# A change to a kernel

A Trainium2 kernel in raw Bass. Each change is traced through the code before it is run; then its result is given, and at the end why.

## The inputs

The reference program's inputs, by name, type and shape:

~~~text
x: float32 [1, 1024, 128]
ctx_1024: float32 [1, 6404, 128]
L0_attn_W_in: float32 [512, 128]
L0_attn_W_conv: float32 [256, 1, 4]
L0_attn_W_xproj: float32 [40, 256]
L0_attn_W_dt: float32 [256, 8]
L0_attn_b_dt: float32 [256]
L0_attn_A_log: float32 [256, 16]
L0_attn_D: float32 [256]
L0_attn_W_out: float32 [128, 256]
L0_xattn_w_q: float32 [128, 128]
L0_xattn_w_kv: float32 [128, 16]
L0_xattn_w_concat: float32 [128, 128]
L0_ffn_sW1: float32 [1, 128, 512]
L0_ffn_sb1: float32 [1, 512]
L0_ffn_sW2: float32 [1, 512, 128]
L0_ffn_sb2: float32 [1, 128]
L0_ffn_rW1: float32 [15, 128, 256]
L0_ffn_rb1: float32 [15, 256]
L0_ffn_rW2: float32 [15, 256, 128]
L0_ffn_rb2: float32 [15, 128]
L0_ffn_gW: float32 [128, 15]
L0_ffn_gb: float32 [15]
L1_attn_w_qkv: float32 [128, 384]
L1_attn_b_qkv: float32 [384]
L1_attn_a_q: float32 [8, 16]
L1_attn_b_q: float32 [16, 8]
L1_attn_a_v: float32 [8, 16]
L1_attn_b_v: float32 [16, 8]
L1_attn_w_proj: float32 [128, 128]
L1_attn_b_proj: float32 [128]
L1_xattn_Wk: float32 [128, 128]
L1_xattn_Wv: float32 [128, 128]
L1_xattn_bv: float32 [128]
L1_xattn_Wq: float32 [128, 128]
L1_xattn_bq: float32 [128]
L1_xattn_Wo: float32 [128, 128]
L1_xattn_bo: float32 [128]
L1_ffn_Wg: float32 [8, 128]
L1_ffn_W1: float32 [8, 256, 128]
L1_ffn_b1: float32 [8, 256]
L1_ffn_W2: float32 [8, 256, 128]
L1_ffn_b2: float32 [8, 256]
L1_ffn_W3: float32 [8, 128, 256]
L1_ffn_b3: float32 [8, 128]
~~~

## The kernel

This version passes the check below. Parts that the changes do not touch are left out, as marked.

~~~python
from contextlib import ExitStack
import concourse.bass as bass
from concourse import mybir
F32 = mybir.dt.float32
BF16 = mybir.dt.bfloat16
F32R = mybir.dt.float32r
ALU = mybir.AluOpType
ACT = mybir.ActivationFunctionType
AX = mybir.AxisListType
P = 128
D = 128
T = 1024
NT = T // P
HALF = 512
H = 16
HD = D // H
CTX = 6404
NCH = -(-CTX // P)
TAIL = CTX - (NCH - 1) * P
EPS = 1e-5
RAISED, PLAIN_OF_PAIR = 7, 11
DIFF_AT = NCH * P
# ... lines 23 to 25 left out
def due(count):
    return not (isinstance(count, int) and count <= 0)
# ... lines 28 to 47 left out
def load_and_constants(k):
# ... lines 49 to 64 left out
    with nc.Block() as block:
        @block.gpsimd
        def _(pool):
# ... lines 68 to 72 left out
        def _(dve):
# ... lines 74 to 86 left out
class Norm:
# ... lines 88 to 111 left out
    def root(self, act):
# ... lines 113 to 116 left out
        if self.store_to is None:
            for h in range(2):
                act.wait_ge(k.turned_ready, 2 * self.n + h + 1)
                nc.scalar.copy(k.x_T[:, h * HALF:(h + 1) * HALF], self.turned[:, h * HALF:(h + 1) * HALF])
    def turn(self, pe, awake=3):
        k, nc = self.k, self.k.nc
        for _ in range(awake if self.store_to is None else 0):
# ... lines 124 to 137 left out
def residual_norm(k, tag, branch, added=False, store=None, turned=None, awake=0, res=None):
    nc = k.nc
    with ExitStack() as tmp:
# ... lines 141 to 143 left out
        with nc.Block() as block:
            @block.vector
            def _(dve):
# ... lines 147 to 155 left out
            def _(act):
                norm.root(act)
            @block.tensor
            def _(pe):
                norm.turn(pe, awake)
            @block.sync
            def _(sp):
                norm.store(sp)
def lay_out(k):
    k.key1_T = k.sb("key1_T", [P, CTX])
    k.val1 = k.sb("val1", [P, NCH, D])
# ... lines 167 to 171 left out
    k.key_stack = k.sb("key_stack", [SPAN2, NCH * P + HALF], F32R, k.layer0)
# ... lines 173 to 175 left out
    k.val_ones = k.sb("val_ones", [P, NCH, 32], F32, k.layer0)
# ... lines 177 to 224 left out
class ContextKeys:
    CUT = 26
    RANGES = [(c0, min(HALF, CTX - c0)) for c0 in range(0, CTX, HALF)]
# ... lines 228 to 243 left out
    def bank(self, r):
        return self.banks[:, self.BANK[r], 0:self.span(r)[1]]
# ... lines 246 to 273 left out
    def make(self, pe, r):
        nc, k = self.k.nc, self.k
        if r == self.DIFF:
            pe.wait_ge(self.k_done, self.AFTER[r])
            (a0, n), (b0, _) = self.RANGES[RAISED], self.RANGES[PLAIN_OF_PAIR]
            nc.tensor.matmul(self.bank(r), k.wk_rep[:], k.ctx_T[:, a0:a0 + n], start=True, stop=False)
            nc.tensor.matmul(self.bank(r), k.wk_neg[:], k.ctx_T[:, b0:b0 + n], start=False, stop=True).then_inc(self.k_made, 1)
# ... lines 281 to 289 left out
        nc.tensor.matmul(self.bank(r), k.wk_rep[:], k.ctx_T[:, c0:c0 + n], start=True, stop=True).then_inc(self.k_made, 1)
    def high_on_act(self, act, r):
        act.wait_ge(self.k_made, r + 1)
        self.k.nc.scalar.activation(self.columns(r), self.bank(r), ACT.Identity, bias=self.k.shift_one[:]).then_inc(self.k_high, 1)
    def high_on_dve(self, dve, r):
        dve.wait_ge(self.k_made, r + 1)
        self.k.nc.vector.tensor_scalar(self.columns(r), self.bank(r), self.k.shift_one[:], None, ALU.add).then_inc(self.k_high, 1)
    def halve(self, dve, r):
        dve.wait_ge(self.k_high, r + 1)
        self.k.nc.vector.scalar_tensor_tensor(out=self.columns(r), in0=self.columns(r).bitcast(F32), scalar=self.k.half_sel[:],
                                              in1=self.bank(r), op0=ALU.mult, op1=ALU.add).then_inc(self.k_done, 1)
    def prepare(self, dve, link):
        nc, k, full = self.k.nc, self.k, NCH - 1
# ... lines 303 to 305 left out
def mamba(k):
    nc, d = k.nc, k.dram
    DI, NS, DR, KC = 2 * D, 16, D // 16, 4
    ROWS = DR + 2 * NS
    LOADS = 6
    GROUPS, SLOTS = 2, NS // 2
    DEPTH = 3
    ctx = ExitStack()
    with ctx:
# ... lines 315 to 362 left out
        def half(x, h):
            return x[:, h * HALF:(h + 1) * HALF]
        def spread(pe, n, s):
# ... lines 366 to 368 left out
            for h in range(2):
                ins = nc.tensor.matmul(half(drive[s], h), ones[lo:lo + 2, :], b_rows[lo:lo + 2, n % SLOTS, h * HALF:(h + 1) * HALF],
                                       start=True, stop=True)
            ins.then_inc(b_ready, 1)
        def add_read(pe, n, s):
# ... lines 374 to 377 left out
            for h in range(2):
                ins = nc.tensor.matmul(half(y[s], h), k.ident[:], read[:, s, h * HALF:(h + 1) * HALF], start=False, stop=True,
# ... lines 380 to 387 left out
        with nc.Block() as block:
            @block.sync
            def _(sp):
# ... lines 391 to 408 left out
                for i, made in ((0, dbc_high), (1, dbc_low)):
                    sp.wait_ge(made, 1)
                    for g in range(GROUPS):
                        first = DR + g * SLOTS
                        sp.dma_start(b_rows[32 * g + i:32 * g + i + 1, :, :].bitcast(F32), dbc_half[i][first:first + SLOTS, :].bitcast(F32)).then_inc(b_moved, 16)
# ... lines 414 to 423 left out
            def _(pool):
# ... lines 425 to 437 left out
            def _(pe):
                pe.wait_ge(in_loaded, 32)
                for c in range(4):
                    for h in range(2):
                        ins = nc.tensor.matmul(half(xz[c], h), w_in[:, c * P:(c + 1) * P], half(k.x_T, h), start=True, stop=True)
# ... lines 443 to 450 left out
                for h in range(2):
                    for s in range(2):
                        ins = nc.tensor.matmul(half(xz[1], h)[0:ROWS, :], w_x[:, s, :], xc[:, s, h * HALF:(h + 1) * HALF],
# ... lines 454 to 458 left out
                for s in range(2):
                    for h in range(2):
                        ins = nc.tensor.matmul(half(xz[2 + s], h), w_dt[:, s * P:(s + 1) * P], dbc[0:DR, h * HALF:(h + 1) * HALF],
# ... lines 462 to 473 left out
                for s in range(2):
                    for h in range(2):
                        nc.tensor.matmul(half(y[s], h), diag[:, s, :], xc[:, s, h * HALF:(h + 1) * HALF], start=True, stop=True,
                                         skip_group_check=True)
                for n in range(NS):
                    for s in range(2):
                        if n + 1 < NS:
                            spread(pe, n + 1, s)
                        elif s == 0:
# ... lines 483 to 497 left out
            def _(act):
# ... lines 499 to 502 left out
                for s in range(2):
                    act.wait_ge(xz_ready, s + 1)
                    nc.scalar.copy(xpad[:, s, PAD:PAD + T], xz[s]).then_inc(xpad_ready, 1)
# ... lines 506 to 517 left out
                nc.scalar.copy(dbc_half[0], dbc).then_inc(dbc_high, 1)
# ... lines 519 to 536 left out
            def _(dve):
# ... lines 538 to 599 left out
def context_attention(k):
    nc = k.nc
    HB = H // 2
    BLK = HB * P
    NB = NT * H // HB
    HALF_P = P // 2
    QUART = BLK // 4
    JOBS = BLK // HALF
    RANGES = [(c0, min(HALF, CTX - c0)) for c0 in range(0, CTX, HALF)]
    NR = len(RANGES)
    TILES = HB * NR
    USED = HB * (NR - 1)
    PLACES = 4
    ctx = ExitStack()
    with ctx:
        q_stack = k.sb("q_stack", [P, NT, BLK], F32R, ctx)
        gathered = k.sb("gathered", [P, NB, QUART], F32, ctx)
        w_out = k.params.x0_w_concat
        with ExitStack() as tmp:
            probs = k.sb("probs", [P, 3, BLK], F32, tmp)
            partial = k.sb("max_partial", [P, 2, HB, NR - 1], F32, tmp)
            raised = k.sb("max_raised", [P, 2, HALF], F32, tmp)
            raise_done = k.sem("max_raise_done")
            neg = k.sb("neg_max", [P, HB], F32, tmp)
            part2 = k.sb("neg_part", [P, 2, HB, 2], F32R, tmp)
            q_first = k.sb("q_first", [P, BLK], F32R, tmp)
            score_ps = k.ps("score_ps", [P, 3, HALF], tmp)
            max_ps = k.ps("max_ps", [P, PLACES, HALF], tmp)
            acc_ps = k.ps("acc_ps", [P, HALF], tmp)
            q_made, q_high, q_minus, q_done = k.sem("q_made"), k.sem("q_high"), k.sem("q_minus_high"), k.sem("q_done")
            first_ready = k.sem("q_first_ready")
            shift_ready = {"A": k.sem("shift_a_ready"), "B": k.sem("shift_b_ready")}
            tile_ready, tile_used, parts_ready, shift_turned = (k.sem("max_ready"), k.sem("max_used"),
                                                                k.sem("neg_parts_ready"), k.sem("shift_turned"))
            score_ready, exp_done, pv_done, acc_used = (k.sem("score_ready"), k.sem("exp_done"), k.sem("pv_done"),
                                                        k.sem("acc_used"))
            job_ready, job_copied = k.sem("layer1_job_ready"), k.sem("layer1_job_copied")
            v_ready, v_taken = k.sem("ctx_v_ready"), k.sem("ctx_v_taken")
            EXPS = NCH * JOBS
            FINISH = ("turned", "recip", "merged", "back", "copied", "projected", "added")
            finished = k.sem("xattn0_tile_step")
            fin_recip = k.sb("xattn0_recip", [P, 4, 4], F32, tmp)
            fin_merged = k.wk_rep
            fin_merged_T = k.sb("xattn0_merged_T", [D, P], F32, tmp)
            res = k.sb("xattn0_res", [P, NT, D], F32, tmp)
            norm = Norm(k, "norm1", tmp, res, max_ps[:, 2:4, :].rearrange("p b n -> p (b n)"))
            TURNED_AT = {8 + 13 * t: t for t in range(NT - 1)}
            BACK_AT = {12 + 13 * t: t for t in range(NT - 1)}
            PROJECTED_AT = {16 + 13 * t: t for t in range(NT - 1)}
            key_jobs = [(c0, min(HALF, CTX - c0)) for c0 in range(0, CTX, HALF)]
            val_jobs = [(c, min(4, NCH - 1 - c)) for c in range(0, NCH - 1, 4)] + [(NCH - 1, 1)]
            KEYS = len(key_jobs)
# ... lines 652 to 683 stand in the diff
                return slice(lo, lo + HALF_P)
            def bank(item):
                return max_ps[:, place[item] % PLACES, :]
            def free_place(pe, item):
# ... lines 688 to 696 stand in the diff
                else:
                    pe.wait_ge(tile_used, used(blk, what))
            def pair(blk, u):
                return blk * HB + u // NR
            def used(blk, u):
                return blk * USED + u // NR * (NR - 1) + u % NR + (u % NR < RAISED)
            def max_tile(pe, blk, u):
                h, (c0, n) = u // NR, RANGES[u % NR] if u % NR != RAISED else (DIFF_AT, HALF)
                if blk == 0:
                    queries, keys = q_first[:, h * P:(h + 1) * P], k.key_stack[:, c0:c0 + n]
                else:
                    queries, keys = q_stack[rows(blk), blk // 2, h * P:(h + 1) * P], k.key_stack[rows(blk), c0:c0 + n]
                nc.tensor.matmul(bank((blk, u))[:, 0:n], queries, keys, start=True, stop=True).then_inc(tile_ready, 1)
            def turn_shift(pe, blk, half):
                first_head = 0 if half == "A" else 4
                pe.wait_ge(parts_ready, 2 * blk + (1 if half == "A" else 2))
                for h in range(4):
                    ins = nc.tensor.transpose(bank((blk, half))[0:2, h * P:(h + 1) * P],
                                              part2[:, blk % 2, first_head + h, :].bitcast(F32), k.ident[:])
# ... lines 716 to 724 stand in the diff
            def take_shift(eng, copy, blk, half):
                eng.wait_ge(shift_turned, 2 * blk + (1 if half == "A" else 2))
                lo = HALF_P * (blk % 2) + TERMS
                cols = slice(0, HALF) if half == "A" else slice(HALF, BLK)
                copy(q_stack[lo:lo + 2, blk // 2, cols], bank((blk, half))[0:2, :]).then_inc(shift_ready[half], 1)
            def q_bank(i):
                if i < HB:
                    return score_ps[:, i % 4, :] if i % 4 < 3 else acc_ps[:]
                return score_ps[:, 0, :]
            def q_rows(i):
                h, half = i % HB, i // HB
                return q_stack[:, 4 * half:4 * half + 4, h * P:(h + 1) * P]
            def make_queries(pe, i):
                if i >= 4:
                    pe.wait_ge(q_done, i - 3 if i < HB else i)
                half = i // HB
                nc.tensor.matmul(q_bank(i), k.wq_rep[:, i % HB, :], k.x_T[:, half * HALF:(half + 1) * HALF], start=True,
                                 stop=True).then_inc(q_made, 1)
            def subtract_high(pe, i):
                pe.wait_ge(q_high, i + 1)
                nc.tensor.matmul(q_bank(i), k.minus_low[:], q_rows(i), start=False, stop=True,
                                 skip_group_check=True).then_inc(q_minus, 1)
            def copy_queries(act, i, ready, done):
                act.wait_ge(ready, i + 1)
                nc.scalar.copy(q_rows(i), q_bank(i).rearrange("p (t c) -> p t c", t=4)).then_inc(done, 1)
            def job_bank(i):
                return acc_ps[:] if i % 2 else score_ps[:, 2, :]
            v_ps = score_ps[:, 1, 0:NCH * HD].rearrange("p (c e) -> p c e", e=HD)
            def value(pe, c):
                n = P if c < NCH - 1 else TAIL
                ins = nc.tensor.matmul(v_ps[0:n, c, :], k.ctx_T[:, c * P:c * P + n], k.w_kv[:, HD:2 * HD], start=True,
                                       stop=True)
                if c == NCH - 1:
                    ins.then_inc(v_ready, 1)
            def take_values(act):
                act.wait_ge(v_ready, 1)
                nc.scalar.copy(k.val_ones[:, 0:NCH - 1, 0:HD], v_ps[:, 0:NCH - 1, :])
                nc.scalar.copy(k.val_ones[0:TAIL, NCH - 1, 0:HD], v_ps[0:TAIL, NCH - 1, :]).then_inc(v_taken, 1)
            def layer1_job(pe, i, to):
                if i < KEYS:
                    c0, cols = key_jobs[i]
                    ins = nc.tensor.matmul(to[:, 0:cols], k.wk1[:], k.ctx_T[:, c0:c0 + cols], start=True, stop=True)
                else:
                    c, m = val_jobs[i - KEYS]
                    n = P if c < NCH - 1 else TAIL
                    for j in range(m):
                        ins = nc.tensor.matmul(to[0:n, j * D:(j + 1) * D], k.ctx_T[:, (c + j) * P:(c + j) * P + n],
                                               k.wv1[:], start=True, stop=True)
                ins.then_inc(job_ready, 1)
            def first_job(pe, i):
                if i >= 2:
                    pe.wait_ge(job_copied, i - 1)
                layer1_job(pe, i, job_bank(i))
            def copy_job(act, i, src):
                act.wait_ge(job_ready, i + 1)
                if i < KEYS:
                    c0, cols = key_jobs[i]
                    ins = nc.scalar.copy(k.key1_T[:, c0:c0 + cols], src[:, 0:cols])
                else:
                    c, m = val_jobs[i - KEYS]
                    n = P if c < NCH - 1 else TAIL
                    ins = nc.scalar.copy(k.val1[0:n, c:c + m, :], src[0:n, 0:m * D].rearrange("p (j e) -> p j e", j=m))
                ins.then_inc(job_copied, 1)
# ... lines 788 to 791 left out
            def jobs_at(u):
                if u < FIRST_JOB:
                    return range(0)
                of = TILES - FIRST_JOB
                early = EARLY_JOBS - HELD
                return range(early * (u - FIRST_JOB) // of, early * (u + 1 - FIRST_JOB) // of)
            held_jobs = range(EARLY_JOBS - HELD, EARLY_JOBS)
            VALUE_AT = {FIRST_JOB + 1 + 3 * c // 2: c for c in range(NCH)}
            def weigh(pe, blk, v):
                if v == 0 and blk > 0:
                    pe.wait_ge(acc_used, blk)
                pe.wait_ge(exp_done, blk * EXPS + JOBS * (v + 1))
                for q in range(4):
                    ins = nc.tensor.matmul(acc_ps[32 * q:32 * q + 32, 0:QUART], k.val_ones[:, v, :],
                                           probs[:, v % 3, q * QUART:(q + 1) * QUART], start=(v == 0), stop=(v == NCH - 1))
                ins.then_inc(pv_done, 1)
            def score(pe, blk, e):
                c, j = divmod(e, JOBS)
                if c == 0:
                    pe.wait_ge(shift_ready["AB"[j]], blk + 1)
                if not (blk == 0 and e < 3):
                    pe.wait_ge(exp_done, blk * EXPS + e - 2)
                nc.tensor.matmul(score_ps[:, e % 3, :], k.key_stack[rows(blk), c * P:(c + 1) * P],
                                 q_stack[rows(blk), blk // 2, j * HALF:(j + 1) * HALF], start=True,
                                 stop=True).then_inc(score_ready, 1)
            def fin(t, step):
                return len(FINISH) * t + FINISH.index(step) + 1
            def turn_heads(pe, t):
                pe.wait_ge(acc_used, 2 * t + 2)
                if t > 0:
                    pe.wait_ge(finished, fin(t - 1, "added"))
                for i in range(4):
                    ins = nc.tensor.transpose(max_ps[:, 0, i * P:(i + 1) * P], gathered[:, 2 * t + i // 2, i % 2 * P:(i % 2 + 1) * P],
                                              k.ident[:])
                ins.then_inc(finished, 1)
            def turn_back(pe, t):
                pe.wait_ge(finished, fin(t, "merged"))
                nc.tensor.transpose(max_ps[:, 1, 0:P], fin_merged[:], k.ident[:]).then_inc(finished, 1)
            def project(pe, t):
                pe.wait_ge(finished, fin(t, "copied"))
                nc.tensor.matmul(max_ps[:, 1, P:2 * P], fin_merged_T[:], w_out[:], start=True, stop=True).then_inc(finished, 1)
            def finish_tile(dve, t):
                dve.wait_ge(finished, fin(t, "turned"))
                sums = max_ps[:, 0, :].rearrange("p (i q r) -> p i q r", i=4, q=4)
                nc.vector.reciprocal(fin_recip[:], sums[:, :, :, HD]).then_inc(finished, 1)
                dve.wait_ge(finished, fin(t, "recip"))
                for a in range(2):
                    dst = fin_merged[:].rearrange("p (a q s e) -> p a s q e", a=2, q=4, s=2)[:, a]
                    ins = nc.vector.tensor_tensor(dst, sums[:, 2 * a:2 * a + 2, :, 0:HD],
                                                  fin_recip[:, 2 * a:2 * a + 2, :].unsqueeze(3).to_broadcast([P, 2, 4, HD]), ALU.mult)
                ins.then_inc(finished, 1)
                dve.wait_ge(finished, fin(t, "back"))
                nc.vector.tensor_copy(fin_merged_T[:], max_ps[:, 1, 0:P]).then_inc(finished, 1)
                dve.wait_ge(finished, fin(t, "projected"))
                nc.vector.tensor_tensor(res[:, t, :], max_ps[:, 1, P:2 * P], k.x_tok[:, t, :], ALU.add).then_inc(finished, 1)
                dve.wait_ge(finished, fin(t, "added"))
                return norm.stats(t)
# ... lines 849 to 858 stand in the diff
                    elif e % 6 == 2 and of > 0:
                        weigh(pe, blk, of - 2)
                        weigh(pe, blk, of - 1)
                    elif e % 6 == 5:
                        weigh(pe, blk, of)
                    if blk == NB - 1 and e in TURNED_AT:
                        turn_heads(pe, TURNED_AT[e])
                    if blk == NB - 1 and e in BACK_AT:
                        turn_back(pe, BACK_AT[e])
# ... lines 868 to 875 stand in the diff
            def exponentiate(act, blk):
                for c in range(NCH):
                    n = P if c < NCH - 1 else TAIL
                    if not (blk == 0 and c < 3):
                        act.wait_ge(pv_done, blk * NCH + c - 2)
                    for j in range(JOBS):
                        e = c * JOBS + j
# ... lines 883 to 900 stand in the diff
                if n >= 2:
                    act.wait_ge(tile_used, used((n - 2) // HB, (n - 2) % HB * NR + PLAIN_OF_PAIR))
                nc.scalar.activation(raised[:, n % 2, :], bank((blk, u)), ACT.Relu).then_inc(raise_done, 1)
            def maximum(dve, blk, u):
                h, r = u // NR, u % NR
                if r == RAISED:
                    return
                dve.wait_ge(tile_ready, blk * TILES + u + 1)
                if r == PLAIN_OF_PAIR:
                    n = pair(blk, u)
                    dve.wait_ge(raise_done, n + 1)
                    nc.vector.tensor_tensor_reduce(raised[:, n % 2, :], bank((blk, u)), raised[:, n % 2, :], 1.0, -3.0e38,
                                                   ALU.add, ALU.max, partial[:, blk % 2, h, r - 1:r]).then_inc(tile_used, 1)
                    return
                r -= r > RAISED
                nc.vector.tensor_reduce(partial[:, blk % 2, h, r:r + 1], bank((blk, u))[:, 0:RANGES[u % NR][1]],
                                        AX.X, ALU.max).then_inc(tile_used, 1)
            def negate(dve, link, blk, half):
                i = 0 if half == "A" else 1
                heads = slice(4 * i, 4 * i + 4)
                dve.wait_ge(tile_used, blk * USED + (i + 1) * USED // 2)
                if blk >= 2:
                    dve.wait_ge(shift_turned, 2 * (blk - 2) + i + 1)
                part = part2[:, blk % 2, heads, :]
                link(nc.vector.tensor_reduce(neg[:, heads], partial[:, blk % 2, heads, :], AX.X, ALU.max, negate=True))
                link(nc.vector.tensor_copy(part[:, :, 0], neg[:, heads]))
                nc.vector.tensor_tensor(part[:, :, 1], neg[:, heads], part[:, :, 0].bitcast(F32), ALU.subtract).then_inc(
                    parts_ready, 1)
            with nc.Block() as block:
                @block.tensor
                def _(pe):
                    make_queries(pe, 0)
                    for i in range(EARLY - 1):
                        make_queries(pe, i + 1)
                        subtract_high(pe, i)
                    for u in range(TILES):
                        if u in MADE_AT:
                            make_queries(pe, MADE_AT[u])
                        if u % NR == 0:
                            pe.wait_ge(first_ready, u // NR + 1)
                        if u == FIRST_JOB:
                            pe.wait_ge(q_done, HB)
                        issue(pe, (0, u))
                        if u in MINUS_AT:
                            subtract_high(pe, MINUS_AT[u])
                        if u in VALUE_AT:
                            value(pe, VALUE_AT[u])
                        for i in jobs_at(u):
                            first_job(pe, i)
                        if u == FIRST_TURN:
# ... lines 951 to 957 stand in the diff
                    pe.wait_ge(q_done, 2 * HB)
                    pe.wait_ge(job_copied, EARLY_JOBS)
                    pe.wait_ge(v_taken, 1)
                    for blk in range(NB):
                        attend(pe, blk)
                    weigh(pe, NB - 1, NCH - 1)
                    turn_heads(pe, NT - 1)
                    turn_back(pe, NT - 1)
                    project(pe, NT - 1)
                    norm.turn(pe)
                @block.scalar
                def _(act):
                    nc.scalar.preload_act_table(ACT.Exp)
                    copy_queries(act, 0, q_made, q_high)
                    for i in range(EARLY - 1):
                        copy_queries(act, i + 1, q_made, q_high)
                        copy_queries(act, i, q_minus, q_done)
                    for u in range(TILES):
                        if u in MADE_AT:
                            copy_queries(act, MADE_AT[u], q_made, q_high)
                        if u in MINUS_AT:
                            copy_queries(act, MINUS_AT[u], q_minus, q_done)
                        for i in jobs_at(u):
                            copy_job(act, i, job_bank(i))
                        if VALUE_AT.get(u) == NCH - 1:
                            take_values(act)
                        if u % NR == RAISED:
                            raise_tile(act, 0, u)
                        if u == FIRST_TURN:
                            take_shift(act, nc.scalar.copy, 0, "A")
                    for i in held_jobs[0:2]:
                        copy_job(act, i, job_bank(i))
                    take_shift(act, nc.scalar.copy, 0, "B")
                    for i in held_jobs[2:4]:
                        copy_job(act, i, job_bank(i))
                    for blk in range(NB):
                        exponentiate(act, blk)
                    take_acc(act, NB - 1)
                    norm.root(act)
                @block.gpsimd
                def _(pool):
                    nc.gpsimd.memset(q_first[HALF_P:P, :].bitcast(F32), 0.0)
                    for h in range(HB):
                        pool.wait_ge(q_done, h + 1)
                        nc.gpsimd.tensor_copy(q_first[0:HALF_P, h * P:(h + 1) * P],
                                              q_stack[0:HALF_P, 0, h * P:(h + 1) * P].bitcast(F32)).then_inc(first_ready, 1)
                @block.vector
                def _(dve):
                    link = k.chain(dve)
                    for blk in range(NB):
                        for u in range(TILES):
                            maximum(dve, blk, u)
                            if u == TILES // 2 - 1:
                                negate(dve, link, blk, "A")
                        negate(dve, link, blk, "B")
                    for t in range(NT):
                        ins = finish_tile(dve, t)
                    norm.normalize(dve, link, ins)
    k.layer0.close()
def choose(nc, link, values, width, pads, n_top, lowest, top8, wanted, left, chosen):
    mark = 2.0 * lowest
    for t in range(NT):
        ins = nc.vector.max(top8[:, t, :], values[:, t, :])
    link(ins)
    link(nc.vector.tensor_copy(wanted[:, :, 0:n_top], top8[:, :, 0:n_top]))
    for t in range(NT):
        ins = nc.vector.match_replace(left[:, t, :], wanted[:, t, :], values[:, t, :], mark)
    link(ins)
    link(nc.vector.tensor_scalar(chosen, left[:, :, 0:width], mark, None, ALU.is_equal))
def experts0(k):
    nc, d = k.nc, k.dram
    E, F, TOP = 15, 2 * P, 3
    STEPS = E + 2
    SLOTS = 2
    PADS = 8 - TOP
    LOWEST = -1.0
    ctx = ExitStack()
    with ctx:
        w1 = k.sb("e0_w1", [P, 2, F], F32, ctx)
        w2 = k.sb("e0_w2", [P, 2, 2, D], F32, ctx)
        gw, gb, b1, b2 = k.params.e0_gw, k.params.e0_gb, k.params.e0_b1, k.params.e0_b2
# ... lines 1039 to 1062 left out
        with ExitStack() as tmp:
# ... lines 1064 to 1145 left out
            def copy_gates(act):
                act.wait_ge(turned, 1)
                nc.scalar.copy(gates_T[:], turn_ps).then_inc(turn_copied, 1)
# ... lines 1149 to 1166 left out
            with nc.Block() as block:
                @block.sync
                def _(sp):
# ... lines 1170 to 1187 left out
                def _(pool):
                    nc.gpsimd.tensor_tensor(k.x_tok[:], k.x_tok[:], k.x_tok[:], ALU.add).then_inc(doubled, 1)
                @block.tensor
                def _(pe):
# ... lines 1192 to 1207 left out
                def _(act):
# ... lines 1209 to 1215 left out
                    nc.scalar.copy(total_T[:, 0:HALF], out_ps[:, 0:HALF]).then_inc(total_copied, 1)
                    norm.root(act)
                @block.vector
                def _(dve):
# ... lines 1220 to 1234 left out
def self_attention(k):
# ... lines 1236 to 1238 left out
    NB = H
    QUART = T // 4
    NRANGE = 2
    TILES = NT * NRANGE
    EXPS = 2 * NT
    PLACES = 4
    BUFS = 4
    ctx = ExitStack()
    with ctx:
# ... lines 1248 to 1252 left out
        with ExitStack() as tmp:
# ... lines 1254 to 1272 left out
            shift_ready = {"A": k.sem("s_shift_a_ready"), "B": k.sem("s_shift_b_ready")}
# ... lines 1274 to 1281 left out
            FIRST_AT = {8 + (3 * u) // 2: u for u in range(TILES)}
            def plain_ps(i):
                return banks[:, PLAIN_IN[i]:PLAIN_IN[i] + 2, :].rearrange("p b n -> p (b n)")
            def product(x):
                kind, half = divmod(x % 4, 2)
                return kind, x // 4, slice(half * HALF, (half + 1) * HALF)
# ... lines 1288 to 1296 left out
            def high_half(act, x):
                act.wait_ge(made, x + 1)
                if product(x)[0]:
                    ins = nc.scalar.copy(stack_of(x), banks[:, MADE_IN[x % 4], :])
# ... lines 1301 to 1313 left out
            FIRST_TURN = 12
            def border(b):
                return [(b + 1, 0)] if b + 1 < NB else [], [(b, "B")]
            items_at = []
            for b in range(NB):
                now = [[] for _ in range(EXPS)]
                if b + 1 < NB:
                    for u in range(1, TILES):
                        now[(u - 1) * (EXPS - 3) // (TILES - 1)].append((b + 1, u))
                    now[EXPS - 5].append((b + 1, "A"))
                    now[EXPS - 1] = border(b + 1)[0] + border(b + 1)[1]
                items_at.append(now)
            order = [(0, u) for u in range(FIRST_TURN + 1)] + [(0, "A")] + [(0, u) for u in range(FIRST_TURN + 1, TILES)]
            order += border(0)[0] + border(0)[1] + [x for now in items_at for some in now for x in some]
            place = {x: i for i, x in enumerate(order)}
            def bank(item):
                return max_ps[:, place[item] % PLACES, :]
            def free_place(pe, item):
                if place[item] < PLACES:
                    return
                blk, what = order[place[item] - PLACES]
                if what in shift_ready:
                    pe.wait_ge(shift_ready[what], blk + 1)
                else:
                    pe.wait_ge(tile_used, blk * TILES + what + 1)
            def max_tile(pe, blk, u):
                t, r = divmod(u, NRANGE)
                nc.tensor.matmul(bank((blk, u)), q_stack[rows(blk), blk // 2, t * P:(t + 1) * P],
                                 key_stack[rows(blk), blk // 2, r * HALF:(r + 1) * HALF], start=True,
                                 stop=True).then_inc(tile_ready, 1)
            def turn_shift(pe, blk, half):
                i = 0 if half == "A" else 1
                pe.wait_ge(parts_ready, 2 * blk + i + 1)
                for t in range(4):
                    ins = nc.tensor.transpose(bank((blk, half))[0:2, t * P:(t + 1) * P],
                                              part2[:, blk % 2, 4 * i + t, :].bitcast(F32), k.ident[:])
                ins.then_inc(shift_turned, 1)
            def issue(pe, item):
                free_place(pe, item)
                if item[1] in shift_ready:
                    turn_shift(pe, *item)
                else:
                    max_tile(pe, *item)
            def score(pe, blk, e):
                c, j = divmod(e, 2)
                if c == 0:
                    pe.wait_ge(shift_ready["AB"[j]], blk + 1)
                n = blk * EXPS + e
# ... lines 1362 to 1376 left out
            PAIRS = list(PAIR_AT.values()) + [H // 2 - 1]
# ... lines 1378 to 1385 left out
            def turn_pair(pe, i):
                g = PAIRS[i]
                pe.wait_ge(acc_used, NB if i == len(PAIRS) - 1 else NB - 1)
# ... lines 1389 to 1410 left out
            def copy_back(act):
                for h in range(2):
                    act.wait_ge(back, h + 1)
                    nc.scalar.copy(merged_T[:, h * HALF:(h + 1) * HALF], back_ps[:, h * HALF:(h + 1) * HALF]).then_inc(back_copied, 1)
# ... lines 1415 to 1429 left out
            def attend(pe, blk):
                for e in range(EXPS):
                    score(pe, blk, e)
                    for item in items_at[blk][e]:
                        if item[1] != "B":
                            issue(pe, item)
# ... lines 1436 to 1439 left out
                    if blk == NB - 1 and e in PAIR_AT:
                        turn_pair(pe, PAIRS.index(PAIR_AT[e]))
                weigh(pe, blk, NT - 2)
                if blk + 1 < NB:
                    issue(pe, (blk + 1, "B"))
            def take_acc(act, blk):
                act.wait_ge(pv_done, (blk + 1) * NT)
                nc.scalar.copy(gathered[:, head(blk), :], acc_ps[:, 0:QUART]).then_inc(acc_used, 1)
            def take_shift(act, blk, half):
                i = 0 if half == "A" else 1
                act.wait_ge(shift_turned, 2 * blk + i + 1)
                lo = HALF_P * (blk % 2) + TERMS
                nc.scalar.copy(q_stack[lo:lo + 2, blk // 2, i * HALF:(i + 1) * HALF],
                               bank((blk, half))[0:2, :]).then_inc(shift_ready[half], 1)
            def exponentiate(act, blk):
                for e in range(EXPS):
                    n = blk * EXPS + e
# ... lines 1457 to 1463 left out
                    if e == EXPS - 5 and blk + 1 < NB:
                        take_shift(act, blk + 1, "A")
                if blk + 1 < NB:
                    take_shift(act, blk + 1, "B")
            def maximum(dve, blk, u):
                t, r = divmod(u, NRANGE)
                dve.wait_ge(tile_ready, blk * TILES + u + 1)
                nc.vector.tensor_reduce(partial[:, blk % 2, t, r:r + 1], bank((blk, u)), AX.X, ALU.max).then_inc(tile_used, 1)
            def negate(dve, link, blk, half):
                i = 0 if half == "A" else 1
                some = slice(4 * i, 4 * i + 4)
                dve.wait_ge(tile_used, blk * TILES + (i + 1) * TILES // 2)
# ... lines 1476 to 1482 left out
            with nc.Block() as block:
                @block.gpsimd
                def _(pool):
# ... lines 1486 to 1515 left out
                def _(pe):
# ... lines 1517 to 1533 left out
                    for x in range(PRODUCTS):
                        make_stack(pe, x)
                        if x in FIRST_AT:
                            if FIRST_AT[x] == 0:
                                pe.wait_ge(halved, 4)
                            issue(pe, (0, FIRST_AT[x]))
                            if FIRST_AT[x] == FIRST_TURN:
                                issue(pe, (0, "A"))
                    pe.wait_ge(halved, PRODUCTS)
                    for item in border(0)[0] + border(0)[1]:
                        issue(pe, item)
                    for blk in range(NB):
                        attend(pe, blk)
                    weigh(pe, NB - 1, NT - 1)
# ... lines 1548 to 1552 left out
                def _(act):
# ... lines 1554 to 1559 left out
                    nc.scalar.copy(val[:, 4:8, :, 0:HD],
# ... lines 1561 to 1564 left out
                    take_shift(act, 0, "A")
                    take_shift(act, 0, "B")
                    for blk in range(NB):
                        exponentiate(act, blk)
                    take_acc(act, NB - 1)
# ... lines 1570 to 1572 left out
                def _(dve):
# ... lines 1574 to 1584 left out
                    for x in range(PRODUCTS):
                        halve(dve, x)
                        if x in FIRST_AT:
                            maximum(dve, 0, FIRST_AT[x])
                            if FIRST_AT[x] == TILES // 2 - 1:
                                negate(dve, link, 0, "A")
                    negate(dve, link, 0, "B")
                    for blk in range(1, NB):
                        for u in range(TILES):
                            maximum(dve, blk, u)
                            if u == TILES // 2 - 1:
                                negate(dve, link, blk, "A")
                        negate(dve, link, blk, "B")
# ... lines 1598 to 1601 left out
def context_attention1(k):
    nc = k.nc
    WIDE, PAIRS = 2 * HALF, NT // 2
    RANGES = [(c0, min(WIDE, CTX - c0)) for c0 in range(0, CTX, WIDE)]
    NR = len(RANGES)
    NS = -(-CTX // HALF)
    NG = -(-NCH // 2)
# ... lines 1609 to 1612 left out
    with ctx:
# ... lines 1614 to 1617 left out
        with ExitStack() as tmp:
# ... lines 1619 to 1623 left out
            top = k.sb("x1_top", [P, NT, NR], F32, tmp)
            neg = k.sb("x1_neg", [P, NT], F32, tmp)
            sums = k.sb("x1_sums", [P, NT, NR], F32, tmp)
# ... lines 1627 to 1647 left out
            def score_step(pe, p, i):
# ... lines 1649 to 1652 left out
                at = NR * t + r
# ... lines 1654 to 1659 left out
            def take_range(dve, p, i):
# ... lines 1661 to 1665 left out
                at = NR * t + r
# ... lines 1667 to 1669 left out
                if r == NR - 1:
                    dve.wait_ge(taken, NR * (t + 1))
# ... lines 1672 to 1678 left out
            def chunks(g):
                return [(j, c, min(P, CTX - c * P)) for j, c in enumerate(range(2 * g, min(2 * g + 2, NCH)))]
            def weigh_turn(pe, p, g):
                G = NG * p + g
                r = (min(CTX, (2 * g + 2) * P) - 1) // WIDE
                pe.wait_ge(exp_done, NR * (2 * p + 1) + r + 1)
# ... lines 1685 to 1692 left out
            def copy_group(eng, copy, p, g):
# ... lines 1694 to 1698 left out
                copy(turned[0:keys, G % DEPTH, 0:cols], turn_ps[0:keys, G % 2, 0:cols]).then_inc(copied[G % 2], 1)
            def weigh_add(pe, p, g):
# ... lines 1701 to 1706 left out
                for j, c, keys in chunks(g):
                    ins = nc.tensor.matmul(acc_ps[:, p % 2, 0:2 * P], k.val1[0:keys, c, :],
                                           turned[0:keys, G % DEPTH, 2 * j * P:2 * (j + 1) * P],
                                           start=(c == 0), stop=(c == NCH - 1), skip_group_check=True)
# ... lines 1711 to 1722 left out
            def invert(dve, p):
                pair = slice(2 * p, 2 * p + 2)
                dve.wait_ge(exp_done, NR * (2 * p + 2))
# ... lines 1726 to 1754 left out
            with nc.Block() as block:
                @block.tensor
                def _(pe):
# ... lines 1758 to 1764 left out
                    for p in range(PAIRS):
                        for g in range(NG):
# ... lines 1767 to 1772 left out
                            elif p > 0:
# ... lines 1774 to 1781 left out
                def _(pool):
# ... lines 1783 to 1786 left out
                def _(dve):
# ... lines 1788 to 1811 left out
                def _(act):
# ... lines 1813 to 1816 left out
                    for i in range(NR + 2):
                        exponentiate(act, i // NR, i % NR)
                    for p in range(PAIRS):
                        for g in range(1, NG, 2):
                            copy_group(act, nc.scalar.copy, p, g)
                            if g in EXP_LATE:
                                i = EXP_LATE[g]
                                exponentiate(act, 2 * p + i // NR, i % NR)
                            if p + 1 < PAIRS and g in EXP_AT:
                                for i in EXP_AT[g]:
                                    exponentiate(act, 2 * p + 2 + i // NR, i % NR)
                    norm.root(act)
def experts1(k, store=None):
# ... lines 1830 to 1834 left out
    with ctx:
# ... lines 1836 to 1864 left out
        with ExitStack() as tmp:
# ... lines 1866 to 1874 left out
            def up(pe, e, s, f, uses):
                pe.wait_ge(up_loaded[s], 32 * (uses + 1))
                first = isinstance(e, int) and e == 0 and f == 0
                for w, ps, ready, used in ((w1, a_ps, a_ready, silu_done), (w2, b_ps, b_ready, hidden_done)):
                    if not first:
# ... lines 1880 to 1937 left out
            def copy_gates(act):
                act.wait_ge(turned, 1)
                nc.scalar.copy(gates_T[:], turn_ps).then_inc(turn_copied, 1)
# ... lines 1941 to 1958 left out
            with nc.Block() as block:
                @block.sync
                def _(sp):
# ... lines 1962 to 1977 left out
                def _(pe):
# ... lines 1979 to 1990 left out
                def _(act):
# ... lines 1992 to 2002 left out
                def _(dve):
# ... lines 2004 to 2035 left out
def kernel(**inputs):
# ... lines 2037 to 2040 left out
    laid = {n: _np.asarray(a) for n, a in inputs.items()}
    laid["x_T"] = laid["x"][0].T
    laid["ctx_T"] = laid.pop("ctx_1024")[0].T
    for n in TRANSPOSED:
        laid[n + "_T"] = laid.pop(n).T
    for n in ("L1_ffn_W1", "L1_ffn_W2", "L1_ffn_W3"):
        laid[n + "_T"] = laid.pop(n).transpose(0, 2, 1)
    for n in PER_FEATURE:
        laid[n + "_p"] = laid.pop(n).reshape(-1, 2, P).transpose(2, 0, 1).reshape(P, -1)
    nc = _bacc.Bacc("TRN2", target_bir_lowering=False, num_devices=1)
    arrays, dram = {}, {}
    for name, a in laid.items():
# ... lines 2053 to 2059 left out
~~~

## The check

Each version is built for the chip and then run in the instruction-level simulator with its race detector on. The run must end, and the outputs must be finite and agree with the reference within bounds. A version can fail by a data race, a semaphore race, a deadlock, NaN or inf, wrong values, a read of memory that it has not written, or a refusal by the build. The simulator fills memory that was never written with NaN and refuses most reads of bytes that still belong to an earlier tile.

## Change 1, to the kernel above

~~~diff
--- before.py
+++ after.py
@@ -652,32 +652,24 @@
             NJOBS = KEYS + len(val_jobs)
             EARLY_JOBS = NJOBS
             HELD = 4
-            late_jobs = list(range(EARLY_JOBS, NJOBS))
-            TURN_AT, LAST_AT, FIRST_TURN = 28, NCH - 1, 66
+            TURN_AFTER, FIRST_TURN = 57, 66
+            LEAD, KEEP, LAST_SLOTS = 4, 4, 96
             first = [(0, u) for u in range(FIRST_TURN + 1)] + [(0, "A")] + [(0, u) for u in range(FIRST_TURN + 1, TILES)]
             def border(b):
-                return [(b + 1, 0)] if b + 1 < NB else [], [(b, "B")]
-            items_at = []
-            job_at = {}
+                ahead = [(b + 1, u) for u in range(LEAD + KEEP)] if b + 1 < NB else []
+                return ahead[:LEAD] + [(b, "B")] + ahead[LEAD:]
+            items_at, shift_at = [], {}
             for b in range(NB):
-                todo = list(range(1, TILES)) if b + 1 < NB else []
-                count = len(todo)
-                for c in range(NCH):
-                    now = ([], [])
-                    if todo and c < LAST_AT:
-                        for j in range(2):
-                            n = (count * (2 * c + j + 1)) // (2 * LAST_AT) - (count * (2 * c + j)) // (2 * LAST_AT)
-                            now[j].extend((b + 1, u) for u in todo[:n])
-                            del todo[:n]
-                        if c == TURN_AT:
-                            now[1].append((b + 1, "A"))
-                    if late_jobs and c in (12, 38):
-                        job_at[b * NCH + c] = late_jobs[0]
-                        now[1].append(("job", late_jobs.pop(0)))
-                    if c == NCH - 1 and b + 1 < NB:
-                        now[1].extend(border(b + 1)[0] + border(b + 1)[1])
+                todo = []
+                if b + 1 < NB:
+                    todo = [(b + 1, u) for u in range(LEAD + KEEP, TURN_AFTER + 1)] + [(b + 1, "A")]
+                    todo += [(b + 1, u) for u in range(TURN_AFTER + 1, TILES)] + border(b + 1)
+                slots = EXPS if b + 2 < NB else LAST_SLOTS
+                for e in range(EXPS):
+                    now = todo[len(todo) * e // slots:len(todo) * (e + 1) // slots]
+                    shift_at.update({(b, e // JOBS): what for _, what in now if what in shift_ready})
                     items_at.append(now)
-            order = first + border(0)[0] + border(0)[1] + [x for now in items_at for half in now for x in half]
+            order = first + border(0) + [x for now in items_at for x in now]
             place = {x: i for i, x in enumerate(order)}
             def rows(blk):
                 lo = HALF_P * (blk % 2)
@@ -688,9 +680,7 @@
                 if place[item] < PLACES:
                     return
                 blk, what = order[place[item] - PLACES]
-                if blk == "job":
-                    pe.wait_ge(job_copied, what + 1)
-                elif what in shift_ready:
+                if what in shift_ready:
                     pe.wait_ge(shift_ready[what], blk + 1)
                 elif what % NR == RAISED:
                     pe.wait_ge(raise_done, pair(blk, what) + 1)
@@ -716,9 +706,7 @@
                 ins.then_inc(shift_turned, 1)
             def issue(pe, item):
                 free_place(pe, item)
-                if item[0] == "job":
-                    layer1_job(pe, item[1], bank(item))
-                elif item[1] in shift_ready:
+                if item[1] in shift_ready:
                     turn_shift(pe, *item)
                 else:
                     max_tile(pe, *item)
@@ -849,10 +837,8 @@
             def attend(pe, blk):
                 for e in range(EXPS):
                     score(pe, blk, e)
-                    items = items_at[blk * NCH + e // JOBS][e % JOBS]
-                    for item in items:
-                        if item[1] != "B":
-                            issue(pe, item)
+                    for item in items_at[blk * EXPS + e]:
+                        issue(pe, item)
                     of = e // 6 * 3
                     if e == 0 and blk > 0:
                         weigh(pe, blk - 1, NCH - 1)
@@ -868,8 +854,6 @@
                     if blk == NB - 1 and e in PROJECTED_AT:
                         project(pe, PROJECTED_AT[e])
                 weigh(pe, blk, NCH - 2)
-                if blk + 1 < NB:
-                    issue(pe, (blk + 1, "B"))
             def take_acc(act, blk):
                 act.wait_ge(pv_done, (blk + 1) * NCH)
                 nc.scalar.copy(gathered[:, blk, :], acc_ps[:, 0:QUART]).then_inc(acc_used, 1)
@@ -883,18 +867,13 @@
                         act.wait_ge(score_ready, blk * EXPS + e + 1)
                         nc.scalar.activation(probs[0:n, c % 3, j * HALF:(j + 1) * HALF], score_ps[0:n, e % 3, :],
                                              ACT.Exp).then_inc(exp_done, 1)
-                        for b, u in items_at[blk * NCH + c][j]:
+                        for b, u in items_at[blk * EXPS + e]:
                             if u not in shift_ready and u % NR == RAISED:
                                 raise_tile(act, b, u)
                         if e == 0 and blk > 0:
                             take_acc(act, blk - 1)
-                    if c == TURN_AT and blk + 1 < NB:
-                        take_shift(act, nc.scalar.copy, blk + 1, "A")
-                    if blk * NCH + c in job_at:
-                        i = job_at[blk * NCH + c]
-                        copy_job(act, i, bank(("job", i)))
-                if blk + 1 < NB:
-                    take_shift(act, nc.scalar.copy, blk + 1, "B")
+                    if (blk, c) in shift_at:
+                        take_shift(act, nc.scalar.copy, blk + 1, shift_at[blk, c])
             def raise_tile(act, blk, u):
                 n = pair(blk, u)
                 act.wait_ge(tile_ready, blk * TILES + u + 1)
@@ -951,7 +930,7 @@
                             issue(pe, (0, "A"))
                     for i in held_jobs[0:2]:
                         first_job(pe, i)
-                    for item in border(0)[0] + border(0)[1]:
+                    for item in border(0):
                         issue(pe, item)
                     for i in held_jobs[2:4]:
                         first_job(pe, i)
~~~

### Trace

1. Hunks in order.
 - 652: drops `late_jobs`, `TURN_AT` and `LAST_AT`. Adds `TURN_AFTER=57`, `LEAD, KEEP, LAST_SLOTS = 4, 4, 96`. `border(b)` now returns eight tiles of block b+1 around `(b,"B")`. `items_at` becomes flat per (block, e). `shift_at` replaces `job_at`. `order` and `place` (banks of `max_ps`) change.
 - 688 and 716: the "job" branches of `free_place` and `issue` go.
 - 849 and 868: `attend` issues every item of a slot, B included, and the trailing B issue goes.
 - 883: `exponentiate` raises the tiles listed in the slot's items and takes shifts from `shift_at` at the end of chunk c.
 - 951: PE runs `border(0)` as one list.

2. Sizes. CTX=6404 gives NCH=51, JOBS=2, EXPS=102, NR=13, HB=8, TILES=104, USED=96, NB=16. EARLY_JOBS = NJOBS, so `late_jobs` was empty and the removed job branches carried no waits that were in use.

3. Order. `first` ends with (0,103). `border(0)` is (1,0),(1,1),(1,2),(1,3),(0,B),(1,4),(1,5),(1,6),(1,7). For b=0, `todo` is (1,8)..(1,57),(1,A),(1,58)..(1,103),(2,0)..(2,3),(1,B),(2,4)..(2,7), which is 50+1+46+9 = 106 items over 102 slots. For b=14 there are 98 items over 96 slots; slot 96 and later give empty slices, so nothing is lost. Tiles still go out in (blk, u) order, so `tile_ready` counts match `blk * TILES + u + 1`.

4. Can A stall? For b=0..13, index 50 falls in e=49 (106*49//102=50, 106*50//102=51), so c=24. Its bank was last held by (b+1,54), which DVE frees after `negate` A without needing A. ACT takes the shift at the end of c=24. The item four places later, index 54, sits in e=52 and waits for `shift_ready["A"]`. ACT's exp 49 needs weigh 21, issued at e=47 by the `e % 6 == 5` branch. No cycle there.

5. Can B stall in the steady state? Index 101 falls in e=98, c=49. It reuses the bank of (b+2,0), which DVE frees after `negate` B of block b+1. Exp 98 waits for weigh 46, which PE issues at e=98 after B, and B does not wait for that ACT work. Index 105, (b+2,7), falls in e=101 and waits for `shift_ready["B"]`, taken at the end of c=49. ACT raises (b+2,7) at e=101, after that shift, so the two do not cross. For b=14, B is in e=95, c=47, after (15,103) in the same slot, and its reused bank is that of (15,100). That holds too.

6. Do the extra early tiles read memory that is ready? (1,0)..(1,7) read `q_stack[rows(1), 0, 0:128]`. PE has passed `pe.wait_ge(q_done, HB)` at FIRST_JOB, which covers all eight heads of t=0. The columns read in `key_stack` are those of block 0's tiles, including DIFF_AT for tile 7. Shift writes for block 0 go to partitions in the lower half. Nothing new is unordered here.

7. Which instruction empties each raised tile? Tile u with `u % NR == RAISED` (7, 20, ..., 98) is skipped by DVE (`if r == RAISED: return`) and emptied only by `raise_tile`, the sole place that does `.then_inc(raise_done, 1)`. There are two call sites. One is ACT's opening loop: `if u % NR == RAISED: raise_tile(act, 0, u)`, for block 0 only. The other is in `exponentiate`: `for b, u in items_at[blk * EXPS + e]`.

8. Question: is (1,7) covered by either? LEAD+KEEP=8, so `range(LEAD + KEEP)` is 0..7, and tile 7 lies in `border(0)`. Only `border(b + 1)` is put in `items_at`, so borders 1 and up are listed, but `border(0)` is issued directly by PE in `for item in border(0): issue(pe, item)`. On ACT, the code between the opening loop and `exponentiate` is: two held jobs, `take_shift(... 0, "B")`, two held jobs. No raise stands there. `todo` for b=0 starts at (1,8). Before the change, border held only (1,0) and tile (1,7) was among the items. So no instruction raises (1,7).

9. Consequence, with numbers. PE issues (1,4), (1,5) and (1,6). For (1,7) it waits for `shift_ready["B"]` >= 1, which ACT supplies after held jobs 0 and 1; the matmul then goes out. In `attend(pe, 0)`, e=0 issues (1,8), e=1 (1,9), e=2 (1,10), e=3 (1,11), since 106*e//102 = e for e up to 4. Their banks were held by (1,4), (1,5), (1,6) and (1,7).

10. For (1,11), `free_place` takes `what % NR == RAISED` and waits `raise_done >= pair(1,7)+1 = 8+0+1 = 9`. Block 0 makes exactly 8 raises (heads 0..7), so `raise_done` is 8.

11. Could a later raise fill the count? The next ACT raise is (1,20), index 12 of `todo`, slot e=12 or thereabouts. It waits `tile_ready >= 104+20+1 = 125`, so it needs the matmul of (1,20), which follows (1,11) on PE. PE stands at (1,11). Its wait is in the PE stream, so scores from e=4 on and the weighs behind it never issue. ACT runs exps 0..3 and then waits `score_ready >= 5`. DVE, after (1,10), waits for `tile_ready` of (1,11). All three are stopped for ever. Even without the bank wait, `maximum(dve, 1, 11)` waits `raise_done >= 9`, the same missing increment.

12. Other places. The left-out four lines after `copy_job` sit outside the engine programs printed here, and both ACT's program and `exponentiate` are fully visible. `shift_at` entries for A and B have different c in every block, so neither overwrites the other. No shape or buffer changes, so space is unaffected.

13. Weighing: the fault does not depend on timing. Tile (1,7) moved into the border that PE issues before attending, while ACT's only raises for block 1 come from `items_at`. The eight raises of block 0 cannot meet the wait for nine. No earlier race or bad read appears on the way. The forecast is a deadlock at block 0, e=3, with PE waiting for `raise_done`.

Verdict before the run: it deadlocks (chance of passing: 3 in 100).

### Result

The version deadlocked.

~~~text
DeadlockException: Deadlock detected!
simulate(): machine quiescent with 42 timeline(s) still parked — deadlock:
  core 0 I-12455: parked on SemWait { wait: SyncWait { sync_type: semaphore, id: 164, ant_name: Some("score_ready"), wait_mode: sem_ge_imm, wait_value: Some(5), wait_reg: None }, receive_overhead_ns: 8 }
  core 0 I-1540: parked on SemWait { wait: SyncWait { sync_type: semaphore, id: 152, ant_name: Some("max_raise_done"), wait_mode: sem_ge_imm, wait_value: Some(9), wait_reg: None }, receive_overhead_ns: 29 }
~~~

## Trying a fix

Steps 8 to 10 found this fault: `max_raise_done` 9 is the wait for (1,7) before (1,11), and `score_ready` 5 is ACT behind the stopped scores. ACT must raise what `border(0)` issues, after shift B of block 0, since (1,7) reuses that bank.

~~~diff
--- before.py
+++ after.py
@@ -968,4 +968,7 @@
                         copy_job(act, i, job_bank(i))
                     take_shift(act, nc.scalar.copy, 0, "B")
+                    for b, u in border(0):
+                        if u not in shift_ready and u % NR == RAISED:
+                            raise_tile(act, b, u)
                     for i in held_jobs[2:4]:
                         copy_job(act, i, job_bank(i))
~~~

The loop raises only (1,7), giving the ninth increment in pair order. Its waits are `tile_ready` 112 and `tile_used` 83; PE can issue (1,7) once shift B is taken, and DVE needs no later ACT work to reach 83. Later borders are already in `items_at`, so no tile is raised twice. The remaining risk is a fault hidden in the new steady order or at the last block, though the bank and shift waits there appear to close. Chance of passing: 88 in 100.

The patched version passed the check.

The pass confirms that the ninth raise was what the failing run lacked, and that the new steady order and the last block hide no second fault that this check meets; the patched version was not run on a chip. The patch cures the fault and keeps the whole change. It gives up a little freedom on ACT: `held_jobs[2:4]` are copied behind the raise.

## Why change 1 failed

The rule comes from the code: every RAISED tile needs one `raise_tile`, because no other printed line increments `raise_done`. Before the change, `border(0)` held no tile of block 1 but tile 0, so each of that block's RAISED tiles stood in `items_at`, where ACT finds its raises. A chip would hang as well (not run): the Trainium skill's page on debugging hangs lists unsatisfiable semaphore waits as a cause.

The trace in hindsight. The forecast was right. Steps 7 and 8 decided it: they listed both raise sites and found the moved tile in neither. Steps 9 to 11 gave both waits that the message prints. The 106 items, the bank sequence and the 125 for (1,20) recount correctly. Step 6 leans on FIRST_JOB, whose definition is left out. The steady-state doubts about A and B in steps 4 and 5 were not reached by the failing run; the patched version passed with that schedule.

To carry over. When a schedule change moves work items from one list to another, check every engine that walks the old list: here PE walked the new border, while ACT still found its raises for block 1 only in the slot items.
